# A change to a kernel

A Trainium2 kernel in Tile for eight cores. Each change is traced through the code before it is run; then its result is given, and at the end why.

## The inputs

From the reference program:

~~~python
kernel_name = 'mk_recurrent_d1_jaxref_r4_7fe1a6'
~~~

The reference program's inputs, by name, type and shape, before any split over the cores:

~~~text
L0_attn_u: bfloat16 [8, 1024, 256]
L0_attn_in_proj_w: bfloat16 [1156, 256]
L0_attn_conv_w: bfloat16 [640, 4]
L0_attn_conv_b: bfloat16 [640]
L0_attn_dt_bias: bfloat16 [4]
L0_attn_A_log: bfloat16 [4]
L0_attn_D: bfloat16 [4]
L0_attn_rms_w: bfloat16 [512]
L0_attn_out_w: bfloat16 [256, 512]
L0_ffn_gate_w: bfloat16 [16, 256]
L0_ffn_w_gate: bfloat16 [16, 256, 128]
L0_ffn_w_up: bfloat16 [16, 256, 128]
L0_ffn_w_down: bfloat16 [16, 128, 256]
L0_ffn_ws_gate: bfloat16 [256, 128]
L0_ffn_ws_up: bfloat16 [256, 128]
L0_ffn_ws_down: bfloat16 [128, 256]
~~~

## The kernel

This version passes the check below.

~~~python
import concourse.bass as bass
import concourse.tile as tile
from concourse import mybir
from concourse.libnrt import (
    PhysicalAddress,
    get_dma_mask_from_physical,
    logical_to_physical_core_id,
)
AF = mybir.ActivationFunctionType
OP = mybir.AluOpType
BF = mybir.dt.bfloat16
F32 = mybir.dt.float32
I32 = mybir.dt.int32
U32 = mybir.dt.uint32
AX = mybir.AxisListType
ET = mybir.EngineType
L = 1024
H = 256
NH = 4
E = 16
NB = 31
PIECES = [(0, 2), (2, 4), (4, 6), (6, 8)]
def input_shard_spec():
    return {"L0_attn_u": (("core_a", "core_b", "hbm"), None, None)}
def kernel(tc, ins, outs):
    nc = tc.nc
    out = outs[0]
    u = ins["L0_attn_u"]
    V, S, G, T = nc.vector, nc.scalar, nc.gpsimd, nc.tensor
    order = mybir.DependencyInfo(mybir.DependencyClass.NoSync, mybir.DependencyReason.DATA)
    def after(inst, dep):
        tc.add_manual_dep(inst.ins, dep.ins.name, order, reason="engine order")
    with (
        tc.tile_pool(name="const", bufs=1) as cp,
        tc.tile_pool(name="work", bufs=2) as wp,
        tc.tile_pool(name="xp", bufs=3) as xp,
        tc.tile_pool(name="rp", bufs=1) as rp,
        tc.tile_pool(name="ps", bufs=6, space=bass.MemoryType.PSUM) as pp,
        tc.tile_pool(name="pst", bufs=2, space=bass.MemoryType.PSUM) as pt,
        tc.manual_schedule(),
    ):
        def mm():
            return pp.tile([128, 512], F32, name="mm")
        def tpb():
            return pt.tile([128, 1024], BF, name="tpb")
        def shared_slot(name, n):
            return rp.tile([128, n], BF, name=name)[:]
        wi = ins["L0_attn_in_proj_w"]
        x = cp.tile([128, 8, H], BF, name="x")
        small = cp.tile([20, H], BF, name="small")
        cw = cp.tile([128, 5, 4], BF, name="cw")
        hv = cp.tile([128, 3, NH], BF, name="hv")
        winp = shared_slot("r4b", 2304).rearrange("p (e h) -> p e h", h=H)
        cbT = cp.tile([128, 5], BF, name="cbT")
        ow = cp.tile([128, 2, 512], BF, name="ow")
        rmsw = cp.tile([128, 4], BF, name="rmsw")
        W = cp.tile([128, E + 1, 3, 256], BF, name="W")
        xs = nc.dram_tensor("xs", [NB * 128, H], BF)
        eo = nc.dram_tensor("eo", [NB * 128, H], BF)
        zz = cp.tile([128, H], BF, name="zz")
        V.memset(zz[:].bitcast(U32), 0)
        for c in range(0, 8, 2):
            (nc.sync, nc.scalar)[c // 2 % 2].dma_start(
                out=x[:, c : c + 2, :],
                in_=u[0, c * 128 : (c + 2) * 128, :].rearrange("(c p) h -> p c h", p=128),
            )
        nc.scalar.dma_start(out=small[0:16, :], in_=ins["L0_ffn_gate_w"][:, :])
        nc.sync.dma_start(out=small[16:20, :], in_=wi[1152:1156, :])
        nc.sync.dma_start(out=winp[:, 4:9, :], in_=wi[512:1152, :].rearrange("(e p) h -> p e h", p=128))
        nc.sync.dma_start(out=winp[:, 0:4, :], in_=wi[0:512, :].rearrange("(e p) h -> p e h", p=128))
        nc.sync.dma_start(out=cw[:], in_=ins["L0_attn_conv_w"][:, :].rearrange("(e p) k -> p e k", p=128))
        for i, nm in enumerate(("dt_bias", "A_log", "D")):
            nc.sync.dma_start(out=hv[:, i, :], in_=ins["L0_attn_" + nm][:].partition_broadcast(128))
        nc.sync.dma_start(out=xs[:, :].rearrange("(b p) h -> p b h", p=128), in_=zz[:, None, :].broadcast_to([128, NB, H]))
        nc.sync.dma_start(out=cbT[:], in_=ins["L0_attn_conv_b"][:].rearrange("(e p) -> p e", p=128))
        nc.sync.dma_start(out=rmsw[:], in_=ins["L0_attn_rms_w"][:].rearrange("(c p) -> p c", p=128))
        for i, sh in enumerate(("gate", "up")):
            nc.sync.dma_start(out=W[:, E, i], in_=ins["L0_ffn_ws_" + sh][:, :].rearrange("(p k) m -> p (k m)", k=2))
            nc.sync.dma_start(out=W[:, 0:E, i], in_=ins["L0_ffn_w_" + sh][:].rearrange("e (p k) m -> p e (k m)", k=2))
        nc.sync.dma_start(out=W[:, E, 2], in_=ins["L0_ffn_ws_down"][:, :])
        nc.sync.dma_start(out=W[:, 0:E, 2], in_=ins["L0_ffn_w_down"][:].rearrange("e p h -> p e h"))
        nc.sync.dma_start(out=ow[:], in_=ins["L0_attn_out_w"][:, :].rearrange("(o p) c -> p o c", p=128))
        ident = cp.tile([128, 128], BF, name="ident")
        tri = cp.tile([128, 128], BF, name="tri")
        ustr = cp.tile([128, 128], BF, name="ustr")
        slt = cp.tile([128, 128], BF, name="slt")
        ones = cp.tile([128, 128], BF, name="ones")
        nones = cp.tile([128, 128], BF, name="nones")
        V.memset(ones[:], 1.0)
        V.memset(nones[:], -1.0)
        m32 = cp.tile([128, 32], BF, name="m32")
        V.memset(m32[:], 0.0)
        hm = cp.tile([128, 8], F32, name="hm")
        V.memset(hm[:], -0.5)
        eps5 = cp.tile([128, 1], F32, name="eps5")
        V.memset(eps5[:], 1e-5)
        one16 = cp.tile([128, E], F32, name="one16")
        V.memset(one16[:], 1.0)
        R = cp.tile([128, 128], BF, name="R")
        V.memset(R[96:128, :], 0.0)
        ioe = cp.tile([128, E], F32, name="ioe")
        iob = cp.tile([1, 32], F32, name="iob")
        G.affine_select(out=ident[:], in_=ones[:], pattern=[[-1, 128]], compare_op=OP.is_equal, fill=0.0, base=0, channel_multiplier=1)
        for part in range(3):
            G.affine_select(out=m32[part * 32 : part * 32 + 32, :], in_=nones[part * 32 : part * 32 + 32, 0:32], pattern=[[-1, 32]], compare_op=OP.is_equal, fill=0.0, base=0, channel_multiplier=1)
        G.iota(ioe[:], pattern=[[1, E]], base=0, channel_multiplier=0, allow_small_or_imprecise_dtypes=True)
        G.affine_select(out=slt[:], in_=ones[:], pattern=[[1, 128]], compare_op=OP.is_gt, fill=0.0, base=0, channel_multiplier=-1)
        G.affine_select(out=tri[:], in_=ones[:], pattern=[[1, 128]], compare_op=OP.is_ge, fill=0.0, base=0, channel_multiplier=-1)
        G.affine_select(out=ustr[:], in_=ones[:], pattern=[[-1, 128]], compare_op=OP.is_gt, fill=0.0, base=0, channel_multiplier=1)
        maskn = shared_slot("r8b", 4096)
        G.tensor_copy(out=maskn.rearrange("p (a i) -> p a i", i=128), in_=m32[:, :, None].broadcast_to([128, 32, 128]))
        G.iota(iob[:], pattern=[[1, 32]], base=0, channel_multiplier=0, allow_small_or_imprecise_dtypes=True)
        pj = cp.tile([128, 5, L + 3], BF, name="pj")
        G.memset(pj[:, :, 0:3], 0.0)
        dg = cp.tile([128, 20, 128], BF, name="dg")
        G.affine_select(out=dg[:], in_=cw[:].rearrange("p e k -> p (e k)")[:, :, None].broadcast_to([128, 20, 128]), pattern=[[0, 20], [-1, 128]], compare_op=OP.is_equal, fill=0.0, base=0, channel_multiplier=1)
        DI = cp.tile([128, NH, 128], BF, name="DI")
        G.affine_select(out=DI[:], in_=hv[:, 2, :, None].broadcast_to([128, NH, 128]), pattern=[[0, NH], [-1, 128]], compare_op=OP.is_equal, fill=0.0, base=0, channel_multiplier=1)
        CT0 = cp.tile([128, L], BF, name="CT0")
        G.memset(CT0[64:128, :], 0.0)
        BwZ, Ss = [], []
        for i in range(2):
            BwZ.append(cp.tile([128, NH, 128], BF, name=f"BwZ{i}"))
            G.memset(BwZ[i][:, :, 0:64], 0.0)
        for i in range(7):
            Ss.append(cp.tile([128, NH, 128], BF, name=f"S{i}"))
        st = cp.tile([128, 8, 6], F32, name="st")
        mv = cp.tile([128, 8, 2], F32, name="mv")
        rstd = cp.tile([128, 8], F32, name="rstd")
        nmean = cp.tile([128, 8], F32, name="nmean")
        xT = shared_slot("r4", 2048).rearrange("p (a b) -> p a b", a=2)
        xn = shared_slot("r4c", 2048).rearrange("p (c h) -> p c h", h=H)
        xnT = cp.tile([128, 2, L], BF, name="xnT")
        WT = cp.tile([128, 2, 1152], BF, name="WT")
        gdT = cp.tile([128, 2, 20], BF, name="gdT")
        for c in range(8):
            V.bn_stats(out=st[:, c, :], in_=x[:, c, :])
            V.bn_aggr(out=mv[:, c, :], in_=st[:, c, :])
        V.tensor_scalar(out=nmean[:], in0=mv[:, :, 0], scalar1=-1.0, scalar2=None, op0=OP.mult)
        S.activation(rstd[:, 0:1], eps5[:], AF.Sqrt)
        def transpose_tokens(src, dst, q, copy):
            ps = tpb()
            for hh in range(2):
                for c in range(4):
                    T.transpose(ps[:, (hh * 4 + c) * 128 : (hh * 4 + c + 1) * 128], src[:, q * 4 + c, hh::2], ident[:])
            copy(out=dst[:, :, q * 512 : (q + 1) * 512], in_=ps[:].rearrange("p (a b) -> p a b", a=2))
        transpose_tokens(x, xT, 0, S.copy)
        ps = tpb()
        for hh in range(2):
            T.transpose(ps[:, hh * 20 : hh * 20 + 20], small[:, hh::2], ident[0:20, 0:20])
        S.copy(out=gdT[:], in_=ps[:, 0:40].rearrange("p (a b) -> p a b", a=2))
        S.activation(rstd[:], mv[:, :, 1], AF.Sqrt, bias=eps5[:])
        transpose_tokens(x, xT, 1, S.copy)
        V.reciprocal(out=rstd[:], in_=rstd[:])
        for c in range(8):
            V.tensor_scalar(out=xn[:, c, :], in0=x[:, c, :], scalar1=nmean[:, c : c + 1], scalar2=rstd[:, c : c + 1], op0=OP.add, op1=OP.mult)
        def weights(e0, ne, copy):
            ps = tpb()
            for hh in range(2):
                for e in range(ne):
                    T.transpose(ps[:, (hh * ne + e) * 128 : (hh * ne + e + 1) * 128], winp[:, e0 + e, hh::2], ident[:])
            copy(out=WT[:, :, e0 * 128 : (e0 + ne) * 128], in_=ps[:, 0 : 256 * ne].rearrange("p (a b) -> p a b", a=2))
        weights(7, 2, S.copy)
        weights(4, 3, S.copy)
        sgps = mm()
        for hh in range(2):
            T.matmul(sgps[:, 0:16], lhsT=ones[:], rhs=gdT[:, hh, 0:16], start=(hh == 0), stop=(hh == 1))
        lps = mm()
        for c in range(8):
            for hh in range(2):
                T.matmul(lps[:, c * E : (c + 1) * E], lhsT=xT[:, hh, c * 128 : (c + 1) * 128], rhs=gdT[:, hh, 0:16], start=(hh == 0), stop=(hh == 1))
        lg = cp.tile([128, 8, E], F32, name="lg")
        V.tensor_tensor(out=lg[:], in0=sgps[:, None, 0:16].broadcast_to([128, 8, E]), in1=nmean[:, :, None].broadcast_to([128, 8, E]), op=OP.mult)
        V.tensor_tensor(out=lg[:], in0=lg[:], in1=lps[:, 0:128].rearrange("p (c e) -> p c e", c=8), op=OP.add)
        mx = cp.tile([128, 8, 8], F32, name="mx")
        ix = cp.tile([128, 8, 8], U32, name="ix")
        for c in range(8):
            V.max(out=mx[:, c, :], in_=lg[:, c, :])
        for c in range(8):
            V.max_index(out=ix[:, c, :], in_max=mx[:, c, :], in_values=lg[:, c, :])
        ixf = cp.tile([128, 8, 2], F32, name="ixf")
        V.tensor_copy(out=ixf[:], in_=ix[:, :, 0:2])
        oh = cp.tile([128, 2, 8, E], BF, name="oh")
        for k in range(2):
            V.tensor_tensor(out=oh[:, k], in0=ioe[:, None, :].broadcast_to([128, 8, E]), in1=ixf[:, :, k : k + 1].broadcast_to([128, 8, E]), op=OP.is_equal)
        msk = cp.tile([128, 8, E], BF, name="msk")
        V.tensor_tensor(out=msk[:], in0=oh[:, 0], in1=oh[:, 1], op=OP.add)
        transpose_tokens(xn, xnT, 0, S.copy)
        transpose_tokens(xn, xnT, 1, S.copy)
        dps = mm()
        for c in range(8):
            for hh in range(2):
                T.matmul(dps[:, c * NH : (c + 1) * NH], lhsT=xnT[:, hh, c * 128 : (c + 1) * 128], rhs=gdT[:, hh, 16:20], start=(hh == 0), stop=(hh == 1))
        dtr = cp.tile([128, 8, NH], F32, name="dtr")
        V.tensor_tensor(out=dtr[:], in0=dps[:, 0:32].rearrange("p (c h) -> p c h", c=8), in1=hv[:, None, 0, :].broadcast_to([128, 8, NH]), op=OP.add)
        sg = cp.tile([128, 8, 2], F32, name="sg")
        V.tensor_tensor(out=sg[:], in0=mx[:, :, 0:2], in1=rstd[:, :, None].broadcast_to([128, 8, 2]), op=OP.mult)
        V.tensor_scalar(out=sg[:], in0=sg[:], scalar1=-87.0, scalar2=None, op0=OP.max)
        def in_proj(e, q, copy):
            ps = mm()
            for hh in range(2):
                T.matmul(ps[:], lhsT=WT[:, hh, 512 + e * 128 : 640 + e * 128], rhs=xnT[:, hh, q * 512 : (q + 1) * 512], start=(hh == 0), stop=(hh == 1))
            copy(out=pj[:, e, 3 + q * 512 : 3 + (q + 1) * 512], in_=ps[:])
        rps = mm()
        nps = mm()
        def rank_matmuls():
            for c in range(8):
                T.matmul(nps[:, 0:E], lhsT=ones[:], rhs=msk[:, c, :], start=(c == 0), stop=(c == 7))
            T.matmul(rps[:, 0:128], lhsT=slt[:], rhs=msk[:].rearrange("p c e -> p (c e)"), start=True, stop=False, skip_group_check=True)
            for c in range(7):
                T.matmul(rps[:, (c + 1) * E : 128].rearrange("p (c e) -> p c e", e=E), lhsT=ones[:], rhs=msk[:, c : c + 1, :].broadcast_to([128, 7 - c, E]), start=False, stop=(c == 6), skip_group_check=True)
        S.activation(dtr[:], dtr[:], AF.Softplus)
        in_proj(4, 0, S.copy)
        rank_matmuls()
        nbi = cp.tile([128, E], I32, name="nbi")
        V.tensor_scalar(out=nbi[:], in0=nps[:, 0:E], scalar1=127.0, scalar2=None, op0=OP.add)
        V.tensor_single_scalar(out=nbi[:], in_=nbi[:], scalar=7, op=OP.arith_shift_right)
        nbf = cp.tile([128, E], F32, name="nbf")
        V.tensor_copy(out=nbf[:], in_=nbi[:])
        incl = cp.tile([128, E], F32, name="incl")
        V.tensor_tensor_scan(out=incl[:], data0=one16[:], data1=nbf[:], initial=0.0, op0=OP.mult, op1=OP.add)
        offs = cp.tile([128, E], F32, name="offs")
        V.tensor_tensor(out=offs[:], in0=incl[:], in1=nbf[:], op=OP.subtract)
        V.tensor_scalar(out=offs[:], in0=offs[:], scalar1=128.0, scalar2=None, op0=OP.mult)
        rk = cp.tile([128, 8, E], F32, name="rk")
        V.tensor_tensor(out=rk[:], in0=rps[:, 0:128].rearrange("p (c e) -> p c e", c=8), in1=offs[:, None, :].broadcast_to([128, 8, E]), op=OP.add)
        rk2 = cp.tile([128, 2, 8, E], F32, name="rk2")
        V.tensor_tensor(out=rk2[:], in0=oh[:], in1=rk[:, None].broadcast_to([128, 2, 8, E]), op=OP.mult)
        posf = cp.tile([128, 2, 8], F32, name="posf")
        V.reduce_sum(out=posf[:], in_=rk2[:], axis=AX.X)
        pos = cp.tile([128, 2, 8], I32, name="pos")
        V.tensor_copy(out=pos[:], in_=posf[:])
        for c in range(8):
            for k in range(2):
                i = G.indirect_dma_start(out=xs[:, :], out_offset=bass.IndirectOffsetOnAxis(ap=pos[:, k, c : c + 1], axis=0), in_=xn[:, c, :], in_offset=None)
                if c + k > 0:
                    tc.declare_no_dep(i.ins, group="sc", reason="distinct rows")
                tc.add_to_no_dep_group("sc", i.ins)
        in_proj(4, 1, S.copy)
        ea = cp.tile([128, NH], F32, name="ea")
        S.activation(ea[:], hv[:, 1, :], AF.Exp)
        S.activation(sg[:], sg[:], AF.Exp, scale=-1.0)
        dta = cp.tile([128, 8, NH], F32, name="dta")
        V.tensor_tensor(out=dta[:], in0=dtr[:], in1=ea[:, None, :].broadcast_to([128, 8, NH]), op=OP.mult)
        V.tensor_scalar(out=dta[:], in0=dta[:], scalar1=-1.0, scalar2=-110.0, op0=OP.mult, op1=OP.max)
        dap = cp.tile([128, 2, 3, 32], BF, name="dap")
        V.tensor_copy(out=dap[:, 0], in_=dta[:].rearrange("p c h -> p (c h)")[:, None, :].broadcast_to([128, 3, 32]))
        V.tensor_tensor(out=dap[:, 1], in0=dta[:].rearrange("p c h -> p (c h)")[:, None, :].broadcast_to([128, 3, 32]), in1=dap[:, 0], op=OP.subtract)
        for e in range(3):
            in_proj(e, 0, S.copy)
        ctp = mm()
        for part in range(2):
            T.matmul(ctp[0:96, 0:128], lhsT=dap[:, part].rearrange("p a b -> p (a b)"), rhs=tri[:], start=(part == 0), stop=(part == 1))
        cps = mm()
        for i, w in enumerate((ustr, ones)):
            for part in range(2):
                T.matmul(cps[:, i * 32 : (i + 1) * 32], lhsT=w[:], rhs=dap[:, part, 0], start=(part == 0), stop=(part == 1))
        r1 = cp.tile([96, 128], F32, name="r1")
        V.tensor_copy(out=R[0:96, :], in_=ctp[0:96, 0:128])
        V.tensor_tensor(out=r1[:], in0=ctp[0:96, 0:128], in1=R[0:96, :], op=OP.subtract)
        for p0 in (32, 64):
            V.tensor_copy(out=R[p0 : p0 + 32, :], in_=r1[p0 : p0 + 32, :])
        V.tensor_tensor(out=R[64:96, :], in0=r1[64:96, :], in1=R[64:96, :], op=OP.subtract)
        Rm = shared_slot("r8a", 4096)
        Lm = cp.tile([128, 8, NH, 128], BF, name="Lm")
        for q in range(4):
            V.tensor_tensor(out=Rm[:, q * 1024 : (q + 1) * 1024].rearrange("p (a i) -> p a i", i=128), in0=maskn[:, q * 1024 : (q + 1) * 1024].rearrange("p (a i) -> p a i", i=128), in1=R[:, None, :].broadcast_to([128, 8, 128]), op=OP.mult)
        dec = cp.tile([128, 2, 8, NH], F32, name="dec")
        S.activation(dec[:].rearrange("p a c h -> p (a c h)"), cps[:, 0:64], AF.Exp)
        ecT = cp.tile([32, 128], BF, name="ecT")
        S.activation(ecT[:], ctp[0:32, 0:128], AF.Exp)
        ecd = nc.dram_tensor("ecd", [32, 128], BF)
        nc.sync.dma_start(out=ecd[:, :], in_=ecT[:])
        ecb = cp.tile([128, 8, NH, 128], BF, name="ecb")
        nc.sync.dma_start(out=ecb[:].rearrange("p c h i -> p (c h i)"), in_=ecd[:, :].flatten().partition_broadcast(128))
        nbig = cp.tile([128, 128], BF, name="nbig")
        V.tensor_scalar(out=nbig[:], in0=ident[:], scalar1=-32768.0, scalar2=None, op0=OP.mult)
        cmp = cp.tile([1, 32, E], F32, name="cmp")
        V.tensor_tensor(out=cmp[:], in0=incl[0:1, None, :].broadcast_to([1, 32, E]), in1=iob[:, :, None].broadcast_to([1, 32, E]), op=OP.is_le)
        bxf = cp.tile([1, 32], F32, name="bxf")
        V.reduce_sum(out=bxf[:], in_=cmp[:], axis=AX.X)
        bx = cp.tile([1, 32], I32, name="bx")
        V.tensor_copy(out=bx[:], in_=bxf[:])
        weights(0, 4, S.copy)
        in_proj(3, 0, S.copy)
        for e in range(4):
            in_proj(e, 1, V.tensor_copy if e < 2 else S.copy)
        for c in range(8):
            ps = mm()
            T.matmul(ps[:], lhsT=nones[:], rhs=Rm[:, c * 512 : (c + 1) * 512], start=True, stop=False)
            T.matmul(ps[:], lhsT=R[:], rhs=maskn[:, c * 512 : (c + 1) * 512], start=False, stop=False)
            T.matmul(ps[:].rearrange("p (h i) -> p h i", h=NH), lhsT=nbig[:], rhs=ustr[:, None, :].broadcast_to([128, NH, 128]), start=False, stop=True)
            S.activation(Lm[:, c].rearrange("p h i -> p (h i)"), ps[:], AF.Exp)
        V.tensor_scalar(out=sg[:], in0=sg[:], scalar1=1.0, scalar2=None, op0=OP.add)
        V.reciprocal(out=sg[:], in_=sg[:])
        ssum = cp.tile([128, 8], F32, name="ssum")
        V.tensor_tensor(out=ssum[:], in0=sg[:, :, 0], in1=sg[:, :, 1], op=OP.add)
        V.tensor_scalar(out=ssum[:], in0=ssum[:], scalar1=1e-20, scalar2=None, op0=OP.add)
        V.reciprocal(out=ssum[:], in_=ssum[:])
        rw = cp.tile([128, 8, 2], F32, name="rw")
        V.tensor_tensor(out=rw[:], in0=sg[:], in1=ssum[:, :, None].broadcast_to([128, 8, 2]), op=OP.mult)
        V.tensor_scalar(out=rw[:], in0=rw[:], scalar1=2.5, scalar2=None, op0=OP.mult)
        zt = shared_slot("r8b", 4096).rearrange("p (h i) -> p h i", h=NH)
        xc = cp.tile([128, 5, L], BF, name="xc")
        ash = cp.tile([128, L], BF, name="ash")
        def conv(e, q):
            ps = mm()
            for k in range(4):
                T.matmul(ps[:], lhsT=dg[:, e * 4 + k, :], rhs=pj[:, e, q * 512 + k : q * 512 + k + 512], start=(k == 0), stop=(k == 3))
            S.activation(xc[:, e, q * 512 : (q + 1) * 512], ps[:], AF.Silu, bias=cbT[:, e : e + 1])
        def zproj(h, q):
            sl = slice(q * 512, (q + 1) * 512)
            ps = mm()
            for hh in range(2):
                T.matmul(ps[:], lhsT=WT[:, hh, h * 128 : (h + 1) * 128], rhs=xnT[:, hh, sl], start=(hh == 0), stop=(hh == 1))
            S.activation(zt[:, h, sl], ps[:], AF.Tanh, scale=0.5)
        def shared(q):
            sl = slice(q * 512, (q + 1) * 512)
            gu = (mm(), mm())
            for w in range(2):
                for hh in range(2):
                    T.matmul(gu[w][:], lhsT=W[:, E, w, hh * 128 : (hh + 1) * 128], rhs=xnT[:, hh, sl], start=(hh == 0), stop=(hh == 1))
            a = wp.tile([128, 512], BF, name="a")
            S.activation(a[:], gu[0][:], AF.Silu)
            V.tensor_tensor(out=ash[:, sl], in0=a[:], in1=gu[1][:], op=OP.mult)
        XB = cp.tile([128, 8, 5, 128], BF, name="XB")
        rr = cp.tile([128, 8], F32, name="rr")
        owT = cp.tile([128, 4, H], BF, name="owT")
        def state(c):
            sl = slice(c * 128, (c + 1) * 128)
            ps = tpb()
            for e in (4, 0, 1, 2, 3):
                T.transpose(ps[:, e * 128 : (e + 1) * 128], xc[:, e, sl], ident[:])
            cb = mm()
            T.matmul(cb[:, 0:128], lhsT=xc[:, 4, sl], rhs=CT0[:, sl], start=True, stop=True)
            V.tensor_copy(out=XB[:, c].rearrange("p a b -> p (a b)"), in_=ps[:, 0:640])
            if c < 7:
                bw = BwZ[c % 2]
                V.tensor_tensor(out=bw[:, :, 64:128], in0=XB[:, c, 4, None, 0:64].broadcast_to([128, NH, 64]), in1=dec[:, 0, c, :, None].broadcast_to([128, NH, 64]), op=OP.mult)
                sp = mm()
                for h in range(NH):
                    T.matmul(sp[:, h * 128 : (h + 1) * 128], lhsT=bw[:, h, :], rhs=XB[:, c, h, :], start=True, stop=True)
            CB = wp.tile([128, 128], BF, name="CB")
            S.copy(out=CB[:], in_=cb[:, 0:128])
            if c == 0:
                V.tensor_copy(out=Ss[c][:].rearrange("p a b -> p (a b)"), in_=sp[:])
            elif c < 7:
                for h in range(NH):
                    V.scalar_tensor_tensor(out=Ss[c][:, h, :], in0=Ss[c - 1][:, h, :], scalar=dec[:, 1, c, h : h + 1], in1=sp[:, h * 128 : (h + 1) * 128], op0=OP.mult, op1=OP.add)
            G.tensor_tensor(out=Lm[:, c], in0=Lm[:, c], in1=CB[:, None, :].broadcast_to([128, NH, 128]), op=OP.mult)
            if c > 0:
                G.tensor_tensor(out=ecb[:, c], in0=ecb[:, c], in1=xc[:, 4, None, sl].broadcast_to([128, NH, 128]), op=OP.mult)
        sos = {}
        def output_y(c):
            yp = mm()
            for h in range(NH):
                o = yp[:, h * 128 : (h + 1) * 128]
                T.matmul(o, lhsT=XB[:, c, h, :], rhs=DI[:, h, :], start=True, stop=False)
                T.matmul(o, lhsT=XB[:, c, h, :], rhs=Lm[:, c, h, :], start=False, stop=(c == 0))
                if c > 0:
                    T.matmul(o, lhsT=Ss[c - 1][:, h, :], rhs=ecb[:, c, h, :], start=False, stop=True)
            yg = wp.tile([128, NH, 128], BF, name="yg")
            V.scalar_tensor_tensor(out=yg[:], in0=zt[:, :, c * 128 : (c + 1) * 128], scalar=1.0, in1=yp[:].rearrange("p (h i) -> p h i", h=NH), op0=OP.add, op1=OP.mult)
            y2 = wp.tile([128, NH, 128], BF, name="y2")
            S.activation(y2[:].rearrange("p h i -> p (h i)"), yp[:], AF.Square)
            return yg, y2
        def output_s(c, yg, y2):
            so = mm()
            for h in range(NH):
                T.matmul(so[:, H : H + 1], lhsT=y2[:, h, :], rhs=ones[:, 0:1], start=(h == 0), stop=(h == 3))
            for h in range(NH):
                T.matmul(so[:, 0:H], lhsT=yg[:, h, :], rhs=owT[:, h, :], start=(h == 0), stop=(h == 3))
            V.tensor_scalar(out=rr[:, c : c + 1], in0=so[:, H : H + 1], scalar1=4.0 / 512, scalar2=4e-5, op0=OP.mult, op1=OP.add)
            S.copy(out=s_all[:, c, :], in_=so[:, 0:H])
        def rms(a, b):
            G.tensor_tensor(out=rr[:, a:b], in0=rr[:, a:b], in1=hm[:, a:b], op=OP.pow)
        _, regs = nc.values_load_multi_w_load_instructions(bx[0:1, 0:NB], engines=[ET.PE], min_val=0, max_val=E, skip_runtime_bounds_check_because="a count over 16 experts")
        NG = 8
        xbs, xts, ams = {}, {}, {}
        def blocks(g):
            return range(4 * g, min(4 * g + 4, NB))
        def ex_load(g):
            n = len(blocks(g))
            xbs[g] = xp.tile([128, 4, H], BF, name="xb")
            nc.sync.dma_start(out=xbs[g][:, 0:n, :], in_=xs[g * 512 : g * 512 + n * 128, :].rearrange("(b p) h -> p b h", p=128))
        def ex_transpose(g):
            n = len(blocks(g))
            tp = tpb()
            for hh in range(2):
                for b in range(n):
                    T.transpose(tp[:, (hh * 4 + b) * 128 : (hh * 4 + b + 1) * 128], xbs[g][:, b, hh::2], ident[:])
            xts[g] = wp.tile([128, 2, 4, 128], BF, name="xt")
            V.tensor_copy(out=xts[g][:, :, 0:n, :], in_=tp[:].rearrange("p (a b i) -> p a b i", a=2, b=4)[:, :, 0:n, :])
        def ex_up(g):
            n = len(blocks(g))
            gu = (mm(), mm())
            for w in range(2):
                for b in range(n):
                    for hh in range(2):
                        T.matmul(gu[w][:, b * 128 : (b + 1) * 128], lhsT=W[:, bass.ds(regs[4 * g + b], 1), w, hh * 128 : (hh + 1) * 128].rearrange("p o m -> p (o m)"), rhs=xts[g][:, hh, b, :], start=(hh == 0), stop=(hh == 1))
            a = wp.tile([128, 512], BF, name="a")
            S.activation(a[:, 0 : n * 128], gu[0][:, 0 : n * 128], AF.Silu)
            ams[g] = wp.tile([128, 512], BF, name="am")
            V.tensor_tensor(out=ams[g][:, 0 : n * 128], in0=a[:, 0 : n * 128], in1=gu[1][:, 0 : n * 128], op=OP.mult)
        def ex_down(g):
            n = len(blocks(g))
            eob = xp.tile([128, 4, H], BF, name="eob")
            for b in range(0, n, 2):
                m = min(2, n - b)
                o = mm()
                for j in range(m):
                    T.matmul(o[:, j * H : (j + 1) * H], lhsT=ams[g][:, (b + j) * 128 : (b + j + 1) * 128], rhs=W[:, bass.ds(regs[4 * g + b + j], 1), 2, :].rearrange("p o m -> p (o m)"), start=True, stop=True)
                S.copy(out=eob[:, b : b + m, :].rearrange("p a b -> p (a b)"), in_=o[:, 0 : m * H])
            nc.sync.dma_start(out=eo[g * 512 : g * 512 + n * 128, :].rearrange("(b p) h -> p b h", p=128), in_=eob[:, 0:n, :])
        for e in (4, 0, 1, 2, 3):
            conv(e, 0)
        nc.sync.dma_start(out=CT0[0:64, 0:512], in_=xc[64:128, 4, 0:512])
        for e in (4, 0, 1, 2, 3):
            conv(e, 1)
        nc.sync.dma_start(out=CT0[0:64, 512:1024], in_=xc[64:128, 4, 512:1024])
        for h in range(NH):
            zproj(h, 0)
        state(0)
        for h in range(NH):
            zproj(h, 1)
        state(1)
        for g in range(3):
            ex_load(g)
        ex_transpose(0)
        for g in range(NG):
            if g + 1 < NG:
                ex_transpose(g + 1)
            if g + 3 < NG:
                ex_load(g + 3)
            ex_up(g)
            if g + 2 < 8:
                state(g + 2)
            elif g == 6:
                shared(0)
            else:
                shared(1)
            ex_down(g)
        dw = shared_slot("r4b", 2304)[:, 0:2048].rearrange("p (a i) -> p a i", i=128)
        G.affine_select(out=dw, in_=rw[:].rearrange("p c k -> p (c k)")[:, :, None].broadcast_to([128, 16, 128]), pattern=[[0, 16], [-1, 128]], compare_op=OP.is_equal, fill=0.0, base=0, channel_multiplier=1)
        s_all = shared_slot("r4c", 2048).rearrange("p (c h) -> p c h", h=H)
        ps = tpb()
        for ct in range(4):
            for o in range(2):
                T.transpose(ps[:, (ct * 2 + o) * 128 : (ct * 2 + o + 1) * 128], ow[:, o, ct * 128 : (ct + 1) * 128], ident[:])
        V.tensor_tensor(out=owT[:], in0=ps[:].rearrange("p (a b) -> p a b", a=4), in1=rmsw[:, :, None].broadcast_to([128, 4, H]), op=OP.mult)
        mineall = shared_slot("r4", 2048).rearrange("p (c h) -> p c h", h=H)
        ye = shared_slot("r8a", 4096).rearrange("p (c k h) -> p c k h", c=8, k=2)
        def gather(c):
            for k in range(2):
                G.indirect_dma_start(out=ye[:, c, k, :], out_offset=None, in_=eo[:, :], in_offset=bass.IndirectOffsetOnAxis(ap=pos[:, k, c : c + 1], axis=0))
        def combine(c):
            f = mm()
            T.matmul(f[:, 0:H], lhsT=ash[:, c * 128 : (c + 1) * 128], rhs=W[:, E, 2, :], start=True, stop=False)
            T.matmul(f[:, 0:H], lhsT=dw[:, 2 * c, :], rhs=ye[:, c, 0, :], start=False, stop=False)
            T.matmul(f[:, 0:H], lhsT=dw[:, 2 * c + 1, :], rhs=ye[:, c, 1, :], start=False, stop=True)
            gg = wp.tile([128, H], BF, name="gg")
            S.activation(gg[:], f[:, 0:H], AF.Silu)
            V.scalar_tensor_tensor(out=gg[:], in0=gg[:], scalar=rr[:, c : c + 1], in1=s_all[:, c, :], op0=OP.mult, op1=OP.mult)
            V.tensor_tensor(out=mineall[:, c, :], in0=gg[:], in1=x[:, c, :], op=OP.add)
        everys = [cp.tile([128, 7, (b - a) * H], BF, name=f"every{i}") for i, (a, b) in enumerate(PIECES)]
        with tc.collective(replica_groups=[list(range(8))], shared_outs=[p[:] for p in everys], sems=len(PIECES)) as cc:
            def send(i):
                a, b = PIECES[i]
                every = everys[i]
                mine = mineall[:, a:b, :]
                for arm in tc.SwitchCoreId([ET.Pool, ET.SP], n=128):
                    lg0 = arm.logical
                    base = lg0 - lg0 % 8
                    phys = [logical_to_physical_core_id(base + r, arm.node_id_4, trn_type="TRN2") for r in range(8)]
                    masks = [get_dma_mask_from_physical(phys[r], phys[0]) for r in range(8)]
                    if lg0 % 8 == 0:
                        if i == 0:
                            cc.wait_entry_barrier(synchronizes=[p[:] for p in everys])
                        cc.wait_inc(cc.sems[i], sum(bin(m).count("1") for m in masks[1:]), acquire=[every[:]])
                        nc.sync.dma_start(out=out[0, a * 128 : b * 128, :].rearrange("(c p) h -> p c h", p=128), in_=mine)
                        for r in range(1, 8):
                            nc.sync.dma_start(out=out[r, a * 128 : b * 128, :].rearrange("(c p) h -> p c h", p=128), in_=every[:, r - 1, :].rearrange("p (c h) -> p c h", h=H))
                    else:
                        pa = PhysicalAddress.from_phys(phys[0])
                        cc.remote_dma(every[:, lg0 % 8 - 1, :], mine.rearrange("p c h -> p (c h)"), remote_sem=cc.sems[i], pid=pa.pnc, routing_id=pa.rid, dma_engine_mask=masks[lg0 % 8])
            yy = output_y(0)
            for c in range(1, 4):
                nxt = output_y(c)
                output_s(c - 1, *yy)
                yy = nxt
            gather(0)
            gather(1)
            for c in range(4, 8):
                nxt = output_y(c)
                output_s(c - 1, *yy)
                yy = nxt
                if c == 4:
                    rms(0, 4)
                gather(c - 2)
                combine(c - 4)
                if c == 6:
                    send(0)
            output_s(7, *yy)
            gather(6)
            rms(4, 8)
            combine(4)
            send(1)
            gather(7)
            combine(5)
            combine(6)
            send(2)
            combine(7)
            send(3)
~~~

## The check

Each version is built for the chip and then run in the instruction-level simulator with its race detector on. The run must end, and the outputs must be finite and agree with the reference within bounds. A version can fail by a data race, a semaphore race, a deadlock, NaN or inf, wrong values, a read of memory that it has not written, or a refusal by the build. The simulator fills memory that was never written with NaN and refuses most reads of bytes that still belong to an earlier tile. Tile gives a tile its slot at its first write; tiles of one tag take their slots in the order in which the code first writes them, while other ready work may be reordered; a deadlock over slots is found when the kernel is built.

## Change 1, to the kernel above

~~~diff
--- before.py
+++ after.py
@@ -19,7 +19,7 @@
 NH = 4
 E = 16
 NB = 31
-PIECES = [(0, 2), (2, 4), (4, 6), (6, 8)]
+PIECES = [(0, 2), (2, 4), (4, 6), (6, 7), (7, 8)]
 def input_shard_spec():
     return {"L0_attn_u": (("core_a", "core_b", "hbm"), None, None)}
 def kernel(tc, ins, outs):
@@ -57,21 +57,22 @@
         W = cp.tile([128, E + 1, 3, 256], BF, name="W")
         xs = nc.dram_tensor("xs", [NB * 128, H], BF)
         eo = nc.dram_tensor("eo", [NB * 128, H], BF)
-        zz = cp.tile([128, H], BF, name="zz")
-        V.memset(zz[:].bitcast(U32), 0)
+        Lm = cp.tile([128, 8, NH, 128], BF, name="Lm")
+        zz = Lm[:].rearrange("p c h i -> p (c h i)")
         for c in range(0, 8, 2):
             (nc.sync, nc.scalar)[c // 2 % 2].dma_start(
                 out=x[:, c : c + 2, :],
                 in_=u[0, c * 128 : (c + 2) * 128, :].rearrange("(c p) h -> p c h", p=128),
             )
-        nc.scalar.dma_start(out=small[0:16, :], in_=ins["L0_ffn_gate_w"][:, :])
+        nc.sync.dma_start(out=small[0:16, :], in_=ins["L0_ffn_gate_w"][:, :])
         nc.sync.dma_start(out=small[16:20, :], in_=wi[1152:1156, :])
         nc.sync.dma_start(out=winp[:, 4:9, :], in_=wi[512:1152, :].rearrange("(e p) h -> p e h", p=128))
         nc.sync.dma_start(out=winp[:, 0:4, :], in_=wi[0:512, :].rearrange("(e p) h -> p e h", p=128))
         nc.sync.dma_start(out=cw[:], in_=ins["L0_attn_conv_w"][:, :].rearrange("(e p) k -> p e k", p=128))
         for i, nm in enumerate(("dt_bias", "A_log", "D")):
             nc.sync.dma_start(out=hv[:, i, :], in_=ins["L0_attn_" + nm][:].partition_broadcast(128))
-        nc.sync.dma_start(out=xs[:, :].rearrange("(b p) h -> p b h", p=128), in_=zz[:, None, :].broadcast_to([128, NB, H]))
+        for a, n in ((0, 16), (16, 15)):
+            nc.sync.dma_start(out=xs[a * 128 : (a + n) * 128, :].rearrange("(p b) h -> p (b h)", p=128), in_=zz[:, 0 : n * H])
         nc.sync.dma_start(out=cbT[:], in_=ins["L0_attn_conv_b"][:].rearrange("(e p) -> p e", p=128))
         nc.sync.dma_start(out=rmsw[:], in_=ins["L0_attn_rms_w"][:].rearrange("(c p) -> p c", p=128))
         for i, sh in enumerate(("gate", "up")):
@@ -85,30 +86,25 @@
         ustr = cp.tile([128, 128], BF, name="ustr")
         slt = cp.tile([128, 128], BF, name="slt")
         ones = cp.tile([128, 128], BF, name="ones")
-        nones = cp.tile([128, 128], BF, name="nones")
         V.memset(ones[:], 1.0)
-        V.memset(nones[:], -1.0)
-        m32 = cp.tile([128, 32], BF, name="m32")
-        V.memset(m32[:], 0.0)
+        V.memset(zz.bitcast(U32), 0)
         hm = cp.tile([128, 8], F32, name="hm")
         V.memset(hm[:], -0.5)
         eps5 = cp.tile([128, 1], F32, name="eps5")
         V.memset(eps5[:], 1e-5)
         one16 = cp.tile([128, E], F32, name="one16")
         V.memset(one16[:], 1.0)
-        R = cp.tile([128, 128], BF, name="R")
-        V.memset(R[96:128, :], 0.0)
+        zf = cp.tile([128, 128], F32, name="zf")
+        V.memset(zf[:], 0.0)
+        cmask = cp.tile([128, 128], F32, name="cmask")
         ioe = cp.tile([128, E], F32, name="ioe")
         iob = cp.tile([1, 32], F32, name="iob")
         G.affine_select(out=ident[:], in_=ones[:], pattern=[[-1, 128]], compare_op=OP.is_equal, fill=0.0, base=0, channel_multiplier=1)
-        for part in range(3):
-            G.affine_select(out=m32[part * 32 : part * 32 + 32, :], in_=nones[part * 32 : part * 32 + 32, 0:32], pattern=[[-1, 32]], compare_op=OP.is_equal, fill=0.0, base=0, channel_multiplier=1)
         G.iota(ioe[:], pattern=[[1, E]], base=0, channel_multiplier=0, allow_small_or_imprecise_dtypes=True)
         G.affine_select(out=slt[:], in_=ones[:], pattern=[[1, 128]], compare_op=OP.is_gt, fill=0.0, base=0, channel_multiplier=-1)
         G.affine_select(out=tri[:], in_=ones[:], pattern=[[1, 128]], compare_op=OP.is_ge, fill=0.0, base=0, channel_multiplier=-1)
         G.affine_select(out=ustr[:], in_=ones[:], pattern=[[-1, 128]], compare_op=OP.is_gt, fill=0.0, base=0, channel_multiplier=1)
-        maskn = shared_slot("r8b", 4096)
-        G.tensor_copy(out=maskn.rearrange("p (a i) -> p a i", i=128), in_=m32[:, :, None].broadcast_to([128, 32, 128]))
+        G.affine_select(out=cmask[:], in_=zf[:], pattern=[[1, 128]], compare_op=OP.is_ge, fill=-30000.0, base=0, channel_multiplier=-1)
         G.iota(iob[:], pattern=[[1, 32]], base=0, channel_multiplier=0, allow_small_or_imprecise_dtypes=True)
         pj = cp.tile([128, 5, L + 3], BF, name="pj")
         G.memset(pj[:, :, 0:3], 0.0)
@@ -133,9 +129,11 @@
         xnT = cp.tile([128, 2, L], BF, name="xnT")
         WT = cp.tile([128, 2, 1152], BF, name="WT")
         gdT = cp.tile([128, 2, 20], BF, name="gdT")
-        for c in range(8):
-            V.bn_stats(out=st[:, c, :], in_=x[:, c, :])
-            V.bn_aggr(out=mv[:, c, :], in_=st[:, c, :])
+        for c in range(9):
+            if c < 8:
+                V.bn_stats(out=st[:, c, :], in_=x[:, c, :])
+            if c > 0:
+                V.bn_aggr(out=mv[:, c - 1, :], in_=st[:, c - 1, :])
         V.tensor_scalar(out=nmean[:], in0=mv[:, :, 0], scalar1=-1.0, scalar2=None, op0=OP.mult)
         S.activation(rstd[:, 0:1], eps5[:], AF.Sqrt)
         def transpose_tokens(src, dst, q, copy):
@@ -149,8 +147,8 @@
         for hh in range(2):
             T.transpose(ps[:, hh * 20 : hh * 20 + 20], small[:, hh::2], ident[0:20, 0:20])
         S.copy(out=gdT[:], in_=ps[:, 0:40].rearrange("p (a b) -> p a b", a=2))
+        transpose_tokens(x, xT, 1, S.copy)
         S.activation(rstd[:], mv[:, :, 1], AF.Sqrt, bias=eps5[:])
-        transpose_tokens(x, xT, 1, S.copy)
         V.reciprocal(out=rstd[:], in_=rstd[:])
         for c in range(8):
             V.tensor_scalar(out=xn[:, c, :], in0=x[:, c, :], scalar1=nmean[:, c : c + 1], scalar2=rstd[:, c : c + 1], op0=OP.add, op1=OP.mult)
@@ -243,54 +241,52 @@
         dta = cp.tile([128, 8, NH], F32, name="dta")
         V.tensor_tensor(out=dta[:], in0=dtr[:], in1=ea[:, None, :].broadcast_to([128, 8, NH]), op=OP.mult)
         V.tensor_scalar(out=dta[:], in0=dta[:], scalar1=-1.0, scalar2=-110.0, op0=OP.mult, op1=OP.max)
-        dap = cp.tile([128, 2, 3, 32], BF, name="dap")
-        V.tensor_copy(out=dap[:, 0], in_=dta[:].rearrange("p c h -> p (c h)")[:, None, :].broadcast_to([128, 3, 32]))
-        V.tensor_tensor(out=dap[:, 1], in0=dta[:].rearrange("p c h -> p (c h)")[:, None, :].broadcast_to([128, 3, 32]), in1=dap[:, 0], op=OP.subtract)
-        for e in range(3):
+        dap = cp.tile([128, 2, 32], BF, name="dap")
+        V.tensor_copy(out=dap[:, 0], in_=dta[:].rearrange("p c h -> p (c h)"))
+        V.tensor_tensor(out=dap[:, 1], in0=dta[:].rearrange("p c h -> p (c h)"), in1=dap[:, 0], op=OP.subtract)
+        for e in range(2):
             in_proj(e, 0, S.copy)
         ctp = mm()
         for part in range(2):
-            T.matmul(ctp[0:96, 0:128], lhsT=dap[:, part].rearrange("p a b -> p (a b)"), rhs=tri[:], start=(part == 0), stop=(part == 1))
+            T.matmul(ctp[0:32, 0:128], lhsT=dap[:, part], rhs=tri[:], start=(part == 0), stop=(part == 1))
         cps = mm()
-        for i, w in enumerate((ustr, ones)):
+        for i, w in enumerate((ustr, ones, tri)):
             for part in range(2):
-                T.matmul(cps[:, i * 32 : (i + 1) * 32], lhsT=w[:], rhs=dap[:, part, 0], start=(part == 0), stop=(part == 1))
-        r1 = cp.tile([96, 128], F32, name="r1")
-        V.tensor_copy(out=R[0:96, :], in_=ctp[0:96, 0:128])
-        V.tensor_tensor(out=r1[:], in0=ctp[0:96, 0:128], in1=R[0:96, :], op=OP.subtract)
-        for p0 in (32, 64):
-            V.tensor_copy(out=R[p0 : p0 + 32, :], in_=r1[p0 : p0 + 32, :])
-        V.tensor_tensor(out=R[64:96, :], in0=r1[64:96, :], in1=R[64:96, :], op=OP.subtract)
-        Rm = shared_slot("r8a", 4096)
-        Lm = cp.tile([128, 8, NH, 128], BF, name="Lm")
-        for q in range(4):
-            V.tensor_tensor(out=Rm[:, q * 1024 : (q + 1) * 1024].rearrange("p (a i) -> p a i", i=128), in0=maskn[:, q * 1024 : (q + 1) * 1024].rearrange("p (a i) -> p a i", i=128), in1=R[:, None, :].broadcast_to([128, 8, 128]), op=OP.mult)
+                T.matmul(cps[:, i * 32 : (i + 1) * 32], lhsT=w[:], rhs=dap[:, part], start=(part == 0), stop=(part == 1))
+        cumT = cp.tile([32, 128], F32, name="cumT")
+        V.tensor_copy(out=cumT[:], in_=ctp[0:32, 0:128])
+        cumj = cp.tile([128, 32], F32, name="cumj")
+        V.tensor_copy(out=cumj[:], in_=cps[:, 64:96])
         dec = cp.tile([128, 2, 8, NH], F32, name="dec")
         S.activation(dec[:].rearrange("p a c h -> p (a c h)"), cps[:, 0:64], AF.Exp)
         ecT = cp.tile([32, 128], BF, name="ecT")
         S.activation(ecT[:], ctp[0:32, 0:128], AF.Exp)
+        cumd = nc.dram_tensor("cumd", [32, 128], F32)
+        nc.sync.dma_start(out=cumd[:, :], in_=cumT[:])
         ecd = nc.dram_tensor("ecd", [32, 128], BF)
         nc.sync.dma_start(out=ecd[:, :], in_=ecT[:])
+        r16 = rp.tile([128, 4096], F32, name="r16")
+        cumb = r16[:].rearrange("p (a i) -> p a i", i=128)
+        for q in range(2):
+            nc.sync.dma_start(out=r16[:, q * 2048 : (q + 1) * 2048], in_=cumd[q * 16 : (q + 1) * 16, :].flatten().partition_broadcast(128))
         ecb = cp.tile([128, 8, NH, 128], BF, name="ecb")
         nc.sync.dma_start(out=ecb[:].rearrange("p c h i -> p (c h i)"), in_=ecd[:, :].flatten().partition_broadcast(128))
-        nbig = cp.tile([128, 128], BF, name="nbig")
-        V.tensor_scalar(out=nbig[:], in0=ident[:], scalar1=-32768.0, scalar2=None, op0=OP.mult)
         cmp = cp.tile([1, 32, E], F32, name="cmp")
         V.tensor_tensor(out=cmp[:], in0=incl[0:1, None, :].broadcast_to([1, 32, E]), in1=iob[:, :, None].broadcast_to([1, 32, E]), op=OP.is_le)
         bxf = cp.tile([1, 32], F32, name="bxf")
         V.reduce_sum(out=bxf[:], in_=cmp[:], axis=AX.X)
         bx = cp.tile([1, 32], I32, name="bx")
         V.tensor_copy(out=bx[:], in_=bxf[:])
+        for e in range(2, 4):
+            in_proj(e, 0, V.tensor_copy)
+        for e in range(4):
+            in_proj(e, 1, S.copy if e % 2 else V.tensor_copy)
         weights(0, 4, S.copy)
-        in_proj(3, 0, S.copy)
-        for e in range(4):
-            in_proj(e, 1, V.tensor_copy if e < 2 else S.copy)
-        for c in range(8):
-            ps = mm()
-            T.matmul(ps[:], lhsT=nones[:], rhs=Rm[:, c * 512 : (c + 1) * 512], start=True, stop=False)
-            T.matmul(ps[:], lhsT=R[:], rhs=maskn[:, c * 512 : (c + 1) * 512], start=False, stop=False)
-            T.matmul(ps[:].rearrange("p (h i) -> p h i", h=NH), lhsT=nbig[:], rhs=ustr[:, None, :].broadcast_to([128, NH, 128]), start=False, stop=True)
-            S.activation(Lm[:, c].rearrange("p h i -> p (h i)"), ps[:], AF.Exp)
+        def segments(c):
+            for h in range(NH):
+                a = c * NH + h
+                V.scalar_tensor_tensor(out=cumb[:, a, :], in0=cumb[:, a, :], scalar=cumj[:, a : a + 1], in1=cmask[:], op0=OP.subtract, op1=OP.min)
+            S.activation(Lm[:, c].rearrange("p h i -> p (h i)"), r16[:, c * 512 : (c + 1) * 512], AF.Exp)
         V.tensor_scalar(out=sg[:], in0=sg[:], scalar1=1.0, scalar2=None, op0=OP.add)
         V.reciprocal(out=sg[:], in_=sg[:])
         ssum = cp.tile([128, 8], F32, name="ssum")
@@ -300,7 +296,6 @@
         rw = cp.tile([128, 8, 2], F32, name="rw")
         V.tensor_tensor(out=rw[:], in0=sg[:], in1=ssum[:, :, None].broadcast_to([128, 8, 2]), op=OP.mult)
         V.tensor_scalar(out=rw[:], in0=rw[:], scalar1=2.5, scalar2=None, op0=OP.mult)
-        zt = shared_slot("r8b", 4096).rearrange("p (h i) -> p h i", h=NH)
         xc = cp.tile([128, 5, L], BF, name="xc")
         ash = cp.tile([128, L], BF, name="ash")
         def conv(e, q):
@@ -313,7 +308,7 @@
             ps = mm()
             for hh in range(2):
                 T.matmul(ps[:], lhsT=WT[:, hh, h * 128 : (h + 1) * 128], rhs=xnT[:, hh, sl], start=(hh == 0), stop=(hh == 1))
-            S.activation(zt[:, h, sl], ps[:], AF.Tanh, scale=0.5)
+            S.activation(zy[0][:, h, sl], ps[:], AF.Tanh, scale=0.5)
         def shared(q):
             sl = slice(q * 512, (q + 1) * 512)
             gu = (mm(), mm())
@@ -326,41 +321,43 @@
         XB = cp.tile([128, 8, 5, 128], BF, name="XB")
         rr = cp.tile([128, 8], F32, name="rr")
         owT = cp.tile([128, 4, H], BF, name="owT")
-        def state(c):
+        def state_a(c):
             sl = slice(c * 128, (c + 1) * 128)
             ps = tpb()
             for e in (4, 0, 1, 2, 3):
                 T.transpose(ps[:, e * 128 : (e + 1) * 128], xc[:, e, sl], ident[:])
             cb = mm()
             T.matmul(cb[:, 0:128], lhsT=xc[:, 4, sl], rhs=CT0[:, sl], start=True, stop=True)
-            V.tensor_copy(out=XB[:, c].rearrange("p a b -> p (a b)"), in_=ps[:, 0:640])
+            (V.tensor_copy if c < 4 else S.copy)(out=XB[:, c].rearrange("p a b -> p (a b)"), in_=ps[:, 0:640])
             if c < 7:
-                bw = BwZ[c % 2]
-                V.tensor_tensor(out=bw[:, :, 64:128], in0=XB[:, c, 4, None, 0:64].broadcast_to([128, NH, 64]), in1=dec[:, 0, c, :, None].broadcast_to([128, NH, 64]), op=OP.mult)
+                V.tensor_tensor(out=BwZ[c % 2][:, :, 64:128], in0=XB[:, c, 4, None, 0:64].broadcast_to([128, NH, 64]), in1=dec[:, 0, c, :, None].broadcast_to([128, NH, 64]), op=OP.mult)
+            CB = wp.tile([128, 128], BF, name="CB")
+            S.copy(out=CB[:], in_=cb[:, 0:128])
+            return CB
+        def state_b(c, CB):
+            sl = slice(c * 128, (c + 1) * 128)
+            if c < 7:
                 sp = mm()
                 for h in range(NH):
-                    T.matmul(sp[:, h * 128 : (h + 1) * 128], lhsT=bw[:, h, :], rhs=XB[:, c, h, :], start=True, stop=True)
-            CB = wp.tile([128, 128], BF, name="CB")
-            S.copy(out=CB[:], in_=cb[:, 0:128])
-            if c == 0:
-                V.tensor_copy(out=Ss[c][:].rearrange("p a b -> p (a b)"), in_=sp[:])
-            elif c < 7:
-                for h in range(NH):
-                    V.scalar_tensor_tensor(out=Ss[c][:, h, :], in0=Ss[c - 1][:, h, :], scalar=dec[:, 1, c, h : h + 1], in1=sp[:, h * 128 : (h + 1) * 128], op0=OP.mult, op1=OP.add)
-            G.tensor_tensor(out=Lm[:, c], in0=Lm[:, c], in1=CB[:, None, :].broadcast_to([128, NH, 128]), op=OP.mult)
+                    T.matmul(sp[:, h * 128 : (h + 1) * 128], lhsT=BwZ[c % 2][:, h, :], rhs=XB[:, c, h, :], start=True, stop=True)
+                if c == 0:
+                    V.tensor_copy(out=Ss[c][:].rearrange("p a b -> p (a b)"), in_=sp[:])
+                else:
+                    for h in range(NH):
+                        V.scalar_tensor_tensor(out=Ss[c][:, h, :], in0=Ss[c - 1][:, h, :], scalar=dec[:, 1, c, h : h + 1], in1=sp[:, h * 128 : (h + 1) * 128], op0=OP.mult, op1=OP.add)
+            V.tensor_tensor(out=Lm[:, c], in0=Lm[:, c], in1=CB[:, None, :].broadcast_to([128, NH, 128]), op=OP.mult)
+            G.tensor_tensor(out=Lm[:, c], in0=Lm[:, c], in1=DI[:], op=OP.add)
             if c > 0:
                 G.tensor_tensor(out=ecb[:, c], in0=ecb[:, c], in1=xc[:, 4, None, sl].broadcast_to([128, NH, 128]), op=OP.mult)
-        sos = {}
         def output_y(c):
             yp = mm()
             for h in range(NH):
                 o = yp[:, h * 128 : (h + 1) * 128]
-                T.matmul(o, lhsT=XB[:, c, h, :], rhs=DI[:, h, :], start=True, stop=False)
-                T.matmul(o, lhsT=XB[:, c, h, :], rhs=Lm[:, c, h, :], start=False, stop=(c == 0))
+                T.matmul(o, lhsT=XB[:, c, h, :], rhs=Lm[:, c, h, :], start=True, stop=(c == 0))
                 if c > 0:
                     T.matmul(o, lhsT=Ss[c - 1][:, h, :], rhs=ecb[:, c, h, :], start=False, stop=True)
             yg = wp.tile([128, NH, 128], BF, name="yg")
-            V.scalar_tensor_tensor(out=yg[:], in0=zt[:, :, c * 128 : (c + 1) * 128], scalar=1.0, in1=yp[:].rearrange("p (h i) -> p h i", h=NH), op0=OP.add, op1=OP.mult)
+            V.scalar_tensor_tensor(out=yg[:], in0=zy[0][:, :, c * 128 : (c + 1) * 128], scalar=1.0, in1=yp[:].rearrange("p (h i) -> p h i", h=NH), op0=OP.add, op1=OP.mult)
             y2 = wp.tile([128, NH, 128], BF, name="y2")
             S.activation(y2[:].rearrange("p h i -> p (h i)"), yp[:], AF.Square)
             return yg, y2
@@ -412,20 +409,32 @@
                     T.matmul(o[:, j * H : (j + 1) * H], lhsT=ams[g][:, (b + j) * 128 : (b + j + 1) * 128], rhs=W[:, bass.ds(regs[4 * g + b + j], 1), 2, :].rearrange("p o m -> p (o m)"), start=True, stop=True)
                 S.copy(out=eob[:, b : b + m, :].rearrange("p a b -> p (a b)"), in_=o[:, 0 : m * H])
             nc.sync.dma_start(out=eo[g * 512 : g * 512 + n * 128, :].rearrange("(b p) h -> p b h", p=128), in_=eob[:, 0:n, :])
+        zy = []
         for e in (4, 0, 1, 2, 3):
             conv(e, 0)
         nc.sync.dma_start(out=CT0[0:64, 0:512], in_=xc[64:128, 4, 0:512])
         for e in (4, 0, 1, 2, 3):
             conv(e, 1)
         nc.sync.dma_start(out=CT0[0:64, 512:1024], in_=xc[64:128, 4, 512:1024])
+        for g in range(3):
+            ex_load(g)
+        cbs = {}
+        cbs[0] = state_a(0)
+        cbs[1] = state_a(1)
+        for c in range(8):
+            segments(c)
+        state_b(0, cbs[0])
+        r16 = rp.tile([128, 4096], F32, name="r16")
+        zy.append(r16[:, 0:2048].bitcast(BF).rearrange("p (h i) -> p h i", h=NH))
+        ye = r16[:, 2048:4096].bitcast(BF).rearrange("p (c k h) -> p c k h", c=8, k=2)
         for h in range(NH):
             zproj(h, 0)
-        state(0)
+        cbs[2] = state_a(2)
+        state_b(1, cbs[1])
         for h in range(NH):
             zproj(h, 1)
-        state(1)
-        for g in range(3):
-            ex_load(g)
+        cbs[3] = state_a(3)
+        state_b(2, cbs[2])
         ex_transpose(0)
         for g in range(NG):
             if g + 1 < NG:
@@ -433,13 +442,13 @@
             if g + 3 < NG:
                 ex_load(g + 3)
             ex_up(g)
-            if g + 2 < 8:
-                state(g + 2)
-            elif g == 6:
-                shared(0)
-            else:
-                shared(1)
+            if g < 4:
+                cbs[g + 4] = state_a(g + 4)
+            if g < 5:
+                state_b(g + 3, cbs[g + 3])
             ex_down(g)
+        shared(0)
+        shared(1)
         dw = shared_slot("r4b", 2304)[:, 0:2048].rearrange("p (a i) -> p a i", i=128)
         G.affine_select(out=dw, in_=rw[:].rearrange("p c k -> p (c k)")[:, :, None].broadcast_to([128, 16, 128]), pattern=[[0, 16], [-1, 128]], compare_op=OP.is_equal, fill=0.0, base=0, channel_multiplier=1)
         s_all = shared_slot("r4c", 2048).rearrange("p (c h) -> p c h", h=H)
@@ -449,7 +458,6 @@
                 T.transpose(ps[:, (ct * 2 + o) * 128 : (ct * 2 + o + 1) * 128], ow[:, o, ct * 128 : (ct + 1) * 128], ident[:])
         V.tensor_tensor(out=owT[:], in0=ps[:].rearrange("p (a b) -> p a b", a=4), in1=rmsw[:, :, None].broadcast_to([128, 4, H]), op=OP.mult)
         mineall = shared_slot("r4", 2048).rearrange("p (c h) -> p c h", h=H)
-        ye = shared_slot("r8a", 4096).rearrange("p (c k h) -> p c k h", c=8, k=2)
         def gather(c):
             for k in range(2):
                 G.indirect_dma_start(out=ye[:, c, k, :], out_offset=None, in_=eo[:, :], in_offset=bass.IndirectOffsetOnAxis(ap=pos[:, k, c : c + 1], axis=0))
@@ -484,30 +492,26 @@
                         pa = PhysicalAddress.from_phys(phys[0])
                         cc.remote_dma(every[:, lg0 % 8 - 1, :], mine.rearrange("p c h -> p (c h)"), remote_sem=cc.sems[i], pid=pa.pnc, routing_id=pa.rid, dma_engine_mask=masks[lg0 % 8])
             yy = output_y(0)
-            for c in range(1, 4):
-                nxt = output_y(c)
-                output_s(c - 1, *yy)
-                yy = nxt
             gather(0)
-            gather(1)
-            for c in range(4, 8):
+            for c in range(1, 8):
                 nxt = output_y(c)
                 output_s(c - 1, *yy)
                 yy = nxt
                 if c == 4:
                     rms(0, 4)
-                gather(c - 2)
-                combine(c - 4)
-                if c == 6:
+                gather(c)
+                if c >= 5:
+                    combine(c - 5)
+                if c == 7:
                     send(0)
             output_s(7, *yy)
-            gather(6)
             rms(4, 8)
+            combine(3)
+            send(1)
             combine(4)
-            send(1)
-            gather(7)
             combine(5)
+            send(2)
             combine(6)
-            send(2)
+            send(3)
             combine(7)
-            send(3)
+            send(4)
~~~

### Trace

1. The hunks in order.
 - `PIECES` has five entries, so five `everys` tiles and five `cc.sems`.
 - `Lm` moves up. `zz` is now a view of `Lm` instead of a tile, and its memset at the top is removed.
 - The gate load moves from the scalar to the sync queue. The `xs` clear becomes two DMAs from `zz[:, 0 : n * H]`.
 - `nones`, `m32`, `R` and `maskn` (`r8b`) go. `V.memset(zz.bitcast(U32), 0)` is placed after `V.memset(ones[:], 1.0)`. `zf` and `cmask` are new.
 - `bn_stats`/`bn_aggr` are staggered, and the Sqrt moves after a transpose.
 - `dap` loses its middle dim. `cps` takes columns 64..95. `cumT`, `cumj`, `cumd` and `r16` are new; `r1`, `Rm` and `nbig` go.
 - The Lm matmuls become `segments`. `zt` becomes `zy[0]`.
 - `state` splits into `state_a`/`state_b`; DI is added into `Lm`.
 - `r16` is taken a second time for `zy` and `ye`. `shared` moves after the expert loop.
 - The tail order of gather, combine and send changes.

2. Pieces. They cover 0-2, 2-4, 4-6, 6-7 and 7-8. `everys` totals 7 × 8 × 256 × 2 bytes as before. `send(0)` follows `combine(2)` at c=7, so columns 0 and 1 exist. `send(1)` follows `combine(3)`, `send(2)` follows `combine(5)`, `send(3)` follows `combine(6)`, and `send(4)` follows `combine(7)`. Each piece is written before it is sent, and `sems=len(PIECES)` grows with the list.

3. `zz` sizes. `Lm` has 8·4·128 = 4096 columns, and 16·256 = 4096 fits exactly; 15·256 = 3840 also fits. Rows 0..2047 and 2048..3967 cover 31·128 = 3968. The `(p b) h` layout does not matter for a constant fill. Shapes close.

4. `zz` values: who writes these bytes before the DMA reads them? The only write of `Lm` before `segments` is `V.memset(zz.bitcast(U32), 0)`. In the new text the sequence is: `Lm = cp.tile(...)`; `zz = Lm[:].rearrange(...)`; the x, gate and weight loads; then
 `nc.sync.dma_start(out=xs[a * 128 : (a + n) * 128, :]..., in_=zz[:, 0 : n * H])`
 for (0, 16) and (16, 15); then `cbT`, `rmsw`, `W` and `ow`; then the tiles `ident` to `ones`; then `V.memset(ones[:], 1.0)`; and only then the memset of `zz`. The removed lines `zz = cp.tile(...)` and `V.memset(zz[:].bitcast(U32), 0)` stood before every DMA.

5. Could something turn this order round? Dependencies are traced per instruction in program order. A read followed by a write is a write-after-read edge: the memset must wait for the two DMAs, not the reverse. No `after` or manual dependency links them. Rescheduling can move independent work but cannot reverse that edge. The DMA therefore reads `Lm` with no earlier write by any instruction.
 The pool `cp` has one buffer and `Lm` is its own tag, so no earlier tile's data is meant to be there either. This holds on every schedule and every core.

6. What does that read meet? The simulator fills unwritten memory with NaN, and a DMA's read of memory not written is a failure by itself. The tile also has no slot yet, since a slot comes at the first write. If the read were allowed, NaN would go into `xs`, and the rows that the scatter does not fill would carry it into `ex_load` and `ex_transpose`. The unwritten read comes before that.

7. Masks. `cmask` is 0 where i ≥ j and -30000 elsewhere; `zf` is memset before the affine select in program order. `min(cum_i - cum_j, cmask)` gives a decay on and above the diagonal, and exp of -30000 gives 0. `cumj` takes `cps[:, 64:96]`, written with `tri`, the same cumulative sum as `ctp`. Columns 0..95 fit in one bank. The three groups with `start=True` use disjoint columns, each closed before the next starts on the one queue. Closed.

8. `r16` first use. `cumd` is written by DMA from `cumT`, then read into `r16` in halves of 16·128 = 2048 columns. These are DRAM accesses in program order, which Tile tracks, as it does the `ecd` pair. `cumb` is written in place by `segments(c)` and read by the exp on ScalarE, which is a tracked read-after-write. `segments(0)` uses a = 0..3 and columns 0..511; `segments(7)` uses a = 28..31 and columns 3584..4095. In range.

9. `r16` second use. The second `rp.tile(..., name="r16")` has one slot, and its first write is in `zproj(0, 0)`, after `segments(7)`. All readers of the first tile are earlier in program order, so no cycle of slots forms. 2048 fp32 columns are 4096 bf16: 4 × 1024 for `zy` and 8·2·256 for `ye`. `zy.append` precedes the `zproj` calls. Closed.

10. Space per partition. Added: 16384 + 512 (`zf`) + 512 (`cmask`) + 512 (`cumT`) + 128 (`cumj`) = 18048 bytes. Removed: 8192 + 8192 + 512 (`zz`) + 256 (`nones`) + 64 (`m32`) + 256 (`R`) + 512 (`r1`) + 256 (`nbig`) + 256 (`dap`) = 18496 bytes. The total shrinks.

11. State split. `CB` has two slots. The order a0, a1, b0, a2, b1, a3, b2, a4, b3 never needs a third live one. `BwZ[0]` is rewritten by `state_a(2)` after `state_b(0)` read it. The last trips are g=3 with a7 and b6, then g=4 with b7. GpSimd adds DI to `Lm` in SBUF only, which is legal since the Trainium skill (PSUM page) bars that engine from PSUM alone. `XB.T @ (Lm + DI)` equals the two former matmuls.

12. Tail. `rms(0, 4)` at c=4 follows `output_s(3)`; `combine(0)` is at c=5. `rms(4, 8)` follows `output_s(7)` and precedes `combine(4)`. `ye` column 0 is gathered before the loop and column c from 1 on in trip c, each before its combine. Closed.

13. Weighing. Steps 2, 3 and 7 to 12 close. Step 4 does not: the two `xs` clearing DMAs read `zz`, a view of `Lm`, before its only earlier-needed write, on every schedule. The forecast is a read of never-written memory, early in the run or when the tile without a slot is read. NaN in the padding rows would be a later effect of the same fault.

Verdict before the run: it reads memory that it has not written, or goes out of bounds (chance of passing: 4 in 100).

### Result

The version read memory that it had not written, or went out of bounds.

~~~text
concourse.bass_interp.WorkerFailure: Worker process crashed during simulation: 1 (exit code 1), 2 (exit code 1), 3 (exit code 1), 4 (exit code 1), 5 (exit code 1), 6 (exit code 1), 7 (exit code 1), 8 (exit code 1)
Worker 1 raised RuntimeError: Attempt to read data for sbuf tensor Lm_123 (id: 15) accessed memory that's uninitialized
(The other workers' errors are in this exception's `raised`, and on stderr.)
~~~

## Trying a fix

Step 4 of the trace found it: `Lm_123` is the tile `Lm` behind `zz`, and all 8 workers read it uninitialized in the first of the two `xs` clearing DMAs. The repair has to supply the fill first, so the memset moves up to the line after `zz`.

~~~diff
--- before.py
+++ after.py
@@ -60,4 +60,5 @@
         Lm = cp.tile([128, 8, NH, 128], BF, name="Lm")
         zz = Lm[:].rearrange("p c h i -> p (c h i)")
+        V.memset(zz.bitcast(U32), 0)
         for c in range(0, 8, 2):
             (nc.sync, nc.scalar)[c // 2 % 2].dma_start(
@@ -88,5 +89,4 @@
         ones = cp.tile([128, 128], BF, name="ones")
         V.memset(ones[:], 1.0)
-        V.memset(zz.bitcast(U32), 0)
         hm = cp.tile([128, 8], F32, name="hm")
         V.memset(hm[:], -0.5)
~~~

The memset now writes all 4096 columns of `Lm` before the DMAs read 4096 and 3840 of them, and the later `segments` writes wait for those reads. No tile is added, so the space total stays. What remains is that the early stop hid the rest of the change: the reuse of `r16`, the sum of `DI` and `Lm` rounded to bf16, and the five sends. Steps 7 to 12 hold on recounting, so a pass is likely. Chance of passing: 88 in 100.

The patched version passed the check.

The run confirms that filling `Lm` before the two clearing DMAs cures the fault, in the simulator only; it was not run on a chip. The patch gives up a part of the change: the memset of `ones` now follows the large one on VectorE. Moving the DMAs below the memset is another place to mend, but it was not run. "all 8 workers read it uninitialized" goes too far: 8 workers crashed, but only Worker 1's error is printed.

## Why change 1 failed

The deciding rule is the check's own: memory must be written before a DMA reads it. Dependencies follow the order in which the code writes the accesses, so a write placed after a read waits for that read and cannot supply it. Before the change, `V.memset(zz[:].bitcast(U32), 0)` stood ahead of every DMA and gave the clearing DMA a write to wait for.

On a chip (not run there) `xs` would receive whatever SBUF held. `ex_load` brings every block into the experts, padding rows included, but `gather` reads only rows named by `pos`, which the scatter has filled. So the final output might still be right; whether it goes wrong is not settled by the code.

The trace in hindsight. The forecast was right, and by the real cause. Steps 4 and 5 decided it.

Step 11 goes too far with "equals": `DI` is now added into the bf16 tile `Lm`, so the sum is rounded to bf16, where the two former matmuls added their products in fp32 PSUM. The two agree up to that rounding.

The patched version leaves what steps 2, 3 and 7 to 12 describe unchanged, and its pass shows no fault there in the simulator.

To carry over. When a buffer's clearing memset is moved, or its tile replaced by a view of another tile, check that the memset, or another write of the same bytes, still stands in the code before the first instruction that reads them, since a later write is ordered after the read.
